# Decoder layer: cross-attention spread through the next batch's self-attention, ternary weights kept in DRAM, and new placement of the SBUF pools

A Trainium2 kernel in Tile, reviewed for correctness before it was run.

## The reference

~~~python
import numpy as np
import jax
import jax.numpy as jnp
def _softmax(x, axis=-1):
    return jax.nn.softmax(x, axis=axis)
def _gelu(x):
    return jax.nn.gelu(x, approximate=True)
def _silu(x):
    return jax.nn.silu(x)
def _sigmoid(x):
    return jax.nn.sigmoid(x)
def _layernorm(x, axis=-1, eps=1e-05):
    m = jnp.mean(x, axis=axis, keepdims=True)
    v = jnp.var(x, axis=axis, keepdims=True)
    return (x - m) / jnp.sqrt(v + eps)
def _scatter_add(tgt, idx, src, axis=0):
    return tgt.at[idx].add(src)
def _segment_sum(src, seg, n):
    return jax.ops.segment_sum(src, seg, n)
kernel_name = 'mk_decoder_preln_d1_seqx_r4_f5f559'
def setup_inputs(seed: int=0):
    np.random.seed(seed)
    _w = jnp.asarray
    def _rec_inputs():
        import jax
        import jax.numpy as jnp
        _rk = jax.random.key(seed)
        x = 7.22e-05 + 1 * jax.random.normal(jax.random.fold_in(_rk, 1), (4, 512, 512), jnp.float32)
        _lenS = 512 - jax.random.randint(jax.random.fold_in(_rk, 7), (4,), 0, max(1, 512 // 4) + 1, jnp.int32)
        _lenS2 = 512 - jax.random.randint(jax.random.fold_in(_rk, 8), (4,), 0, max(1, 512 // 4) + 1, jnp.int32)
        _ctx_2048P = jax.random.normal(jax.random.fold_in(_rk, 11), (4, 16, 512), jnp.float32)
        _ctx_2048c = jax.random.dirichlet(jax.random.fold_in(_rk, 511), 0.3 * jnp.ones((16,), jnp.float32), (4, 512))
        _ctx_2048t = jnp.einsum('bsk,bkd->bsd', _ctx_2048c, _ctx_2048P)
        _ctx_2048t = _ctx_2048t * jax.lax.rsqrt(jnp.mean(jnp.square(_ctx_2048t)) + 1e-12) * 0.953939
        ctx_2048 = 4.13588e-05 + 0.999923 * (_ctx_2048t + 0.3 * jax.random.normal(jax.random.fold_in(_rk, 611), (4, 512, 512), jnp.float32))
        return (x, ctx_2048)
    x, ctx_2048 = _rec_inputs()
    def _L0_attn_setup():
        import jax, jax.numpy as jnp
        import numpy as np
        import math
        N_Q = 128
        N_K = 128
        N_V = 128
        D_MODEL = 512
        N_HEADS = 16
        B, T = (8, 1024)
        key = jax.random.key(seed)
        ks = jax.random.split(key, 9)
        s = 0.02
        return {'x': jax.random.normal(ks[0], (B, T, D_MODEL), dtype=jnp.float32), 'Wq': jax.random.normal(ks[1], (D_MODEL, N_Q * N_HEADS), dtype=jnp.float32) * s, 'bq': jnp.zeros((N_Q * N_HEADS,), dtype=jnp.float32), 'Wk': jax.random.normal(ks[2], (D_MODEL, N_K * N_HEADS), dtype=jnp.float32) * s, 'bk': jnp.zeros((N_K * N_HEADS,), dtype=jnp.float32), 'Wv': jax.random.normal(ks[3], (D_MODEL, N_V * N_HEADS), dtype=jnp.float32) * s, 'bv': jnp.zeros((N_V * N_HEADS,), dtype=jnp.float32), 'Wo': jax.random.normal(ks[4], (N_V * N_HEADS, D_MODEL), dtype=jnp.float32) * s, 'bo': jnp.zeros((D_MODEL,), dtype=jnp.float32)}
    _L0_attn_all = _L0_attn_setup()
    _L0_attn_in = {k: v for k, v in _L0_attn_all.items() if k in ('Wq', 'bq', 'Wk', 'bk', 'Wv', 'bv', 'Wo', 'bo')}
    del _L0_attn_all
    def _L0_xattn_setup():
        import jax, jax.numpy as jnp
        import numpy as np
        N_HEAD = 8
        key = jax.random.key(seed)
        k1, k2, k3 = jax.random.split(key, 3)
        B, D, L = (4, 256, 512)
        q = jax.random.normal(k1, (B, D, L), dtype=jnp.float32)
        k = jax.random.normal(k2, (B, D, L), dtype=jnp.float32)
        v = jax.random.normal(k3, (B, D, L), dtype=jnp.float32)
        gamma = jnp.ones((), dtype=jnp.float32)
        return {'q': q, 'k': k, 'v': v, 'gamma': gamma}
    _L0_xattn_all = _L0_xattn_setup()
    _L0_xattn_in = {k: v for k, v in _L0_xattn_all.items() if k in ('gamma',)}
    del _L0_xattn_all
    def _L0_ffn_setup():
        import jax, jax.numpy as jnp
        import numpy as np
        D_MODEL = 512
        HIDDEN = int(2 * D_MODEL * 4 / 3)
        def ternary_quant(w):
            s = jnp.mean(jnp.abs(w))
            q = jnp.clip(jnp.round(w / s), -1.0, 1.0) * s
            return w + jax.lax.stop_gradient(q - w)
        key = jax.random.key(seed)
        k0, k1, k2, k3 = jax.random.split(key, 4)
        x = jax.random.normal(k0, (4, 1024, D_MODEL), dtype=jnp.float32)
        std_in = 1.0 / np.sqrt(D_MODEL)
        std_h = 1.0 / np.sqrt(HIDDEN)
        w1 = jax.random.uniform(k1, (HIDDEN, D_MODEL), jnp.float32, -std_in, std_in)
        w3 = jax.random.uniform(k2, (HIDDEN, D_MODEL), jnp.float32, -std_in, std_in)
        w2 = jax.random.uniform(k3, (D_MODEL, HIDDEN), jnp.float32, -std_h, std_h)
        return {'x': x, 'w1': w1, 'w3': w3, 'w2': w2}
    _L0_ffn_all = _L0_ffn_setup()
    _L0_ffn_in = {k: v for k, v in _L0_ffn_all.items() if k in ('w1', 'w3', 'w2')}
    del _L0_ffn_all
    return {'x': x, 'ctx_2048': ctx_2048, 'L0_attn_Wq': _L0_attn_in['Wq'], 'L0_attn_bq': _L0_attn_in['bq'], 'L0_attn_Wk': _L0_attn_in['Wk'], 'L0_attn_bk': _L0_attn_in['bk'], 'L0_attn_Wv': _L0_attn_in['Wv'], 'L0_attn_bv': _L0_attn_in['bv'], 'L0_attn_Wo': _L0_attn_in['Wo'], 'L0_attn_bo': _L0_attn_in['bo'], 'L0_xattn_gamma': _L0_xattn_in['gamma'], 'L0_ffn_w1': _L0_ffn_in['w1'], 'L0_ffn_w3': _L0_ffn_in['w3'], 'L0_ffn_w2': _L0_ffn_in['w2']}
def reference(x, ctx_2048, L0_attn_Wq, L0_attn_bq, L0_attn_Wk, L0_attn_bk, L0_attn_Wv, L0_attn_bv, L0_attn_Wo, L0_attn_bo, L0_xattn_gamma, L0_ffn_w1, L0_ffn_w3, L0_ffn_w2):
    import jax
    import jax.numpy as jnp
    def _L0_attn_ref(x, Wq, bq, Wk, bk, Wv, bv, Wo, bo):
        import jax, jax.numpy as jnp
        import numpy as np
        import math
        N_Q = 128
        N_K = 128
        N_V = 128
        D_MODEL = 512
        N_HEADS = 16
        B, T = (8, 1024)
        Bx, Tx, _ = x.shape
        q = (x @ Wq + bq).reshape(Bx, Tx, N_Q, N_HEADS)
        k = (x @ Wk + bk).reshape(Bx, Tx, N_K, N_HEADS)
        v = (x @ Wv + bv).reshape(Bx, Tx, N_V, N_HEADS)
        q = jnp.transpose(q, (0, 3, 2, 1))
        k = jnp.transpose(k, (0, 3, 1, 2))
        v = jnp.transpose(v, (0, 3, 2, 1))
        att = jax.nn.softmax(q @ k / math.sqrt(N_K), axis=-1)
        y = att @ v
        y = jnp.transpose(y, (0, 2, 1, 3)).reshape(Bx, -1, N_V * N_HEADS)
        return y @ Wo + bo
    def _L0_xattn_ref(q, k, v, gamma):
        import jax, jax.numpy as jnp
        import numpy as np
        N_HEAD = 8
        B, Dq, Lq = q.shape
        Dv, Lk = (v.shape[-2], v.shape[-1])
        h = N_HEAD
        dq = Dq // h
        dv = Dv // h
        qh = q.reshape(B, h, dq, Lq)
        kh = k.reshape(B, h, dq, Lk)
        vh = v.reshape(B, h, dv, Lk)
        scale = 1.0 / jnp.sqrt(jnp.asarray(dq, dtype=q.dtype))
        qk = jnp.einsum('bhdq,bhdl->bhql', qh, kh) * scale
        sm = jax.nn.softmax(qk, axis=-1)
        ret = jnp.einsum('bhql,bhdl->bhdq', sm, vh)
        ret = ret.reshape(B, Dv, Lq)
        return gamma * ret
    def _L0_ffn_ref(x, w1, w3, w2):
        import jax, jax.numpy as jnp
        import numpy as np
        D_MODEL = 512
        HIDDEN = int(2 * D_MODEL * 4 / 3)
        def ternary_quant(w):
            s = jnp.mean(jnp.abs(w))
            q = jnp.clip(jnp.round(w / s), -1.0, 1.0) * s
            return w + jax.lax.stop_gradient(q - w)
        w1q = ternary_quant(w1)
        w3q = ternary_quant(w3)
        w2q = ternary_quant(w2)
        h1 = jnp.einsum('bsd,hd->bsh', x, w1q)
        h3 = jnp.einsum('bsd,hd->bsh', x, w3q)
        g = jax.nn.silu(h1) * h3
        return jnp.einsum('bsh,dh->bsd', g, w2q)
    x = x + _L0_attn_ref(_layernorm(x, axis=-1), L0_attn_Wq, L0_attn_bq, L0_attn_Wk, L0_attn_bk, L0_attn_Wv, L0_attn_bv, L0_attn_Wo, L0_attn_bo)
    x = x + _L0_xattn_ref(_layernorm(x, axis=-1), ctx_2048, ctx_2048, L0_xattn_gamma)
    x = x + _L0_ffn_ref(_layernorm(x, axis=-1), L0_ffn_w1, L0_ffn_w3, L0_ffn_w2)
    return x
_drawn_inputs = setup_inputs
def setup_inputs(seed=0):
    import zlib
    import numpy as np
    out = dict(_drawn_inputs(seed))
    spreads = {'L0_attn_bq': (0.0, 0.388),
     'L0_attn_bk': (0.0, 0.385),
     'L0_attn_bv': (0.0, 0.8),
     'L0_attn_bo': (0.0, 0.1)}
    factors = {}
    for name, (base, spread) in spreads.items():
        noise = np.random.default_rng([zlib.crc32(name.encode()), seed]).standard_normal(out[name].shape)
        drawn = base * np.exp(spread * noise) if base else spread * noise
        out[name] = jnp.asarray(drawn.astype(out[name].dtype))
    for name, factor in factors.items():
        out[name] = (out[name] * factor).astype(out[name].dtype)
    return out
~~~

## The kernel before

This version passed the check below.

~~~python
import math
from contextlib import ExitStack
import concourse.bass as bass
import concourse.tile as tile
from concourse import mybir
from concourse.bass import ts
from concourse.masks import make_identity
from concourse._compat import with_exitstack
F32 = mybir.dt.float32
F32R = mybir.dt.float32r
BF16 = mybir.dt.bfloat16
I8 = mybir.dt.int8
AF = mybir.ActivationFunctionType
ALU = mybir.AluOpType
AX = mybir.AxisListType
P = 128
B, T, D = 4, 512, 512
NC = T // P
KC = D // P
DH = 128
NG, HG = 4, 4
GW = HG * DH
XD = 64
HID = int(2 * D * 4 / 3)
NHC = (HID + P - 1) // P
EPS = 1e-5
@with_exitstack
def decoder_layer_kernel(
    ctx: ExitStack,
    tc: tile.TileContext,
    x: bass.AP,
    kv: bass.AP,
    wq: bass.AP,
    wk: bass.AP,
    wv: bass.AP,
    bqkv: bass.AP,
    wo: bass.AP,
    bo: bass.AP,
    gamma: bass.AP,
    w1t: bass.AP,
    w3t: bass.AP,
    w2t: bass.AP,
    out: bass.AP,
):
    nc = tc.nc
    const = ctx.enter_context(tc.tile_pool(name="const", bufs=1))
    small = ctx.enter_context(tc.tile_pool(name="small", bufs=6))
    psum = ctx.enter_context(
        tc.tile_pool(name="psum", bufs=8, space=bass.MemoryType.PSUM)
    )
    def bank(name):
        return psum.tile([P, 512], F32, tag="bank", name=name)
    x_sb = const.tile([P, B, NC, D], F32, name="x_sb")
    def load_x(b):
        nc.sync.dma_start(x_sb[:, b, :, :], x[b].rearrange("(c p) d -> p c d", p=P))
    load_x(0)
    t8p = ExitStack()
    t8 = t8p.enter_context(tc.tile_pool(name="t8", bufs=1, side="right"))
    t1_8 = t8.tile([P, KC, HID], I8, name="t1_8")
    t3_8 = t8.tile([P, KC, HID], I8, name="t3_8")
    t2_8 = t8.tile([P, NHC, D], I8, name="t2_8")
    scales = {n: const.tile([P, 3], F32, name=f"scales_{n}") for n in ("w1", "w3", "w2")}
    ident = const.tile([P, P], F32, name="ident")
    make_identity(nc, ident)
    ones = const.tile([P, P], F32, name="ones")
    nc.vector.memset(ones, 1.0)
    eps = const.tile([P, 1], F32, name="eps")
    nc.vector.memset(eps, EPS)
    gam = const.tile([P, 1], F32, name="gam")
    def layernorm(b, tag, xn_of):
        mv = small.tile([P, NC, 2], F32, tag="mv", name=f"mv_{tag}_{b}")
        for c in range(NC):
            st = small.tile([P, 6], F32, tag="st", name=f"st_{tag}_{b}_{c}")
            nc.vector.bn_stats(st, x_sb[:, b, c, :])
            nc.vector.bn_aggr(mv[:, c, :], st)
        std = small.tile([P, NC], F32, tag="std", name=f"std_{tag}_{b}")
        nc.scalar.activation(
            std, mv[:, :, 1:2].rearrange("p c s -> p (c s)"), AF.Sqrt, bias=eps
        )
        rstd = small.tile([P, NC], F32, tag="rstd", name=f"rstd_{tag}_{b}")
        nc.vector.reciprocal(rstd, std)
        for c in range(NC):
            nc.vector.tensor_scalar(
                xn_of(c),
                x_sb[:, b, c, :],
                mv[:, c, 0:1],
                rstd[:, c : c + 1],
                ALU.subtract,
                ALU.mult,
            )
            yield c
    def transpose_blocks(dst, src, name, on_act):
        pt = bank(name)
        for k in range(4):
            nc.tensor.transpose(pt[:, ts(k, P)], src[:, ts(k, P)], ident)
        pv = pt.rearrange("p (k t) -> p k t", k=4)
        if on_act:
            nc.scalar.copy(dst, pv)
        else:
            nc.vector.tensor_copy(dst, pv)
    def split_halves(hi, lo, src, on_act):
        if on_act:
            nc.scalar.copy(hi, src)
        else:
            nc.gpsimd.tensor_copy(hi, src)
        nc.vector.tensor_tensor(lo, src, hi.bitcast(F32), ALU.subtract)
    with tc.tile_pool(name="a_x", bufs=4) as axp, tc.tile_pool(
        name="a_g", bufs=1
    ) as agp, tc.tile_pool(name="a_w", bufs=13) as awp, tc.tile_pool(
        name="a_u", bufs=17
    ) as aup, tc.tile_pool(name="a_y", bufs=6) as ayp, tc.tile_pool(
        name="a_m", bufs=5
    ) as amp, tc.tile_pool(name="a_work", bufs=2) as awk, tc.tile_pool(
        name="a_stage", bufs=2
    ) as ast, tc.tile_pool(name="a_dram", bufs=1, space=bass.MemoryType.DRAM) as adp:
        scale = 1.0 / math.sqrt(DH)
        bo_bc = agp.tile([P, D], F32, name="bo_bc")
        folded = {}
        turn = [0]
        def evict(dst, src):
            turn[0] += 1
            if turn[0] % 2:
                nc.scalar.copy(dst, src)
            else:
                nc.vector.tensor_copy(dst, src)
        half = (HID + 1) // 2
        def pieces_of(name):
            if name == "w2":
                rows = [(i, min(P, HID - i * P)) for i in range(NHC)]
                return [(w2t[i * P : i * P + r, :], t2_8[:r, i, :]) for i, r in rows]
            w, t = (w1t, t1_8) if name == "w1" else (w3t, t3_8)
            cols = (slice(0, half), slice(half, HID))
            return [(w[ts(k, P), c], t[:, k, c]) for k in range(KC) for c in cols]
        def staged(src, name):
            r, n = src.shape
            piece = ast.tile([P, half], F32, tag="stage", name=name)[:r, :n]
            nc.sync.dma_start(piece, src)
            return piece
        def quantize_steps(name):
            pieces = pieces_of(name)
            sums = small.tile([P, len(pieces)], F32, tag=f"sums_{name}", bufs=1, name=f"sums_{name}")
            nc.vector.memset(sums, 0.0)
            for i, (src, t) in enumerate(pieces):
                piece = staged(src, f"abs_{name}_{i}")
                nc.vector.tensor_reduce(
                    sums[: piece.shape[0], i : i + 1],
                    piece,
                    AX.X,
                    ALU.add,
                    apply_absolute_value=True,
                )
                yield
            col = small.tile([P, 1], F32, tag="col", name=f"col_{name}")
            nc.vector.reduce_sum(col, sums, axis=AX.X)
            tot = bank(f"tot_{name}")
            nc.tensor.matmul(tot[:, 0:1], lhsT=ones, rhs=col, start=True, stop=True)
            s = scales[name]
            for i, f in enumerate((0.5, -0.5, -1.0)):
                nc.vector.tensor_scalar(
                    s[:, i : i + 1], tot[:, 0:1], 1.0 / (HID * D), f, ALU.mult, ALU.mult
                )
            yield
            for i, (src, t) in enumerate(pieces):
                piece = staged(src, f"tern_{name}_{i}")
                r, n = t.shape
                above = ast.tile([P, half], BF16, tag="above", name=f"above_{name}_{i}")
                nc.vector.tensor_scalar(above[:r, :n], piece, s[:r, 0:1], None, ALU.is_gt)
                nc.vector.scalar_tensor_tensor(
                    t, piece, s[:r, 1:2], above[:r, :n], ALU.is_lt, ALU.subtract
                )
                yield
        def all_steps():
            for name in ("w1", "w3", "w2"):
                yield from quantize_steps(name)
        steps = all_steps()
        def load_rows(src, name):
            t = awp.tile([P, GW], F32, tag="w", name=name)
            nc.sync.dma_start(t, src)
            return t
        def load_w(b, g, j):
            w, n = ((wq, "wq"), (wk, "wk"), (wv, "wv"))[j]
            if b > 0:
                return [load_rows(folded[g, j][ts(k, P), :], f"{n}_{b}_{g}_{k}") for k in range(KC)]
            last = awk.tile([P, GW], F32, tag="last", name=f"{n}_last_{g}")
            nc.sync.dma_start(last, w[g][D - 1 : D, :].to_broadcast([P, GW]))
            kept = adp.tile([D, GW], F32, name=f"{n}_kept_{g}")
            folded[g, j] = kept
            chunks = []
            for k in range(KC):
                t = load_rows(w[g][ts(k, P), :], f"{n}_{b}_{g}_{k}")
                nc.vector.tensor_tensor(t, t, last, ALU.subtract)
                if k == KC - 1:
                    nc.sync.dma_start(t[P - 1 : P, :], bqkv[g : g + 1, ts(j, GW)])
                nc.sync.dma_start(kept[ts(k, P), :], t)
                chunks.append(t)
            return chunks
        def load_wo(b, h):
            return [
                load_rows(wo[h * T + c * P : h * T + (c + 1) * P, :], f"wo_{b}_{h}_{c}")
                for c in range(NC)
            ]
        def mm4(out, lhsT, rhs):
            for k in range(4):
                nc.tensor.matmul(out, lhsT=lhsT(k), rhs=rhs(k), start=(k == 0), stop=(k == 3))
        def normed(b):
            xs = [axp.tile([P, D], F32, tag="xn", name=f"xn_a_{b}_{c}") for c in range(NC)]
            for c in layernorm(b, "a", lambda c: xs[c]):
                nc.vector.memset(xs[c][:, D - 1 : D], 1.0)
            return xs
        def gram_upper(b, xs):
            G = agp.tile([P, KC, D], F32, tag="G", name=f"G_{b}")
            for m in range(KC):
                n = D - m * P
                pg = bank(f"pg_{b}_{m}")
                mm4(pg[:, :n], lambda c: xs[c][:, ts(m, P)], lambda c: xs[c][:, m * P :])
                evict(G[:, m, m * P :], pg[:, :n])
            return G
        def gram_lower(b, G):
            for rows in ((1, 2), (3,)):
                pt = bank(f"gt_{b}_{rows[0]}")
                n = 0
                for j in rows:
                    for i in range(j):
                        nc.tensor.transpose(pt[:, ts(n + i, P)], G[:, i, ts(j, P)], ident)
                    evict(G[:, j, : j * P], pt[:, n * P : (n + j) * P])
                    n += j
        def values_out(b, h, xs):
            w = load_wo(b, h)
            us = []
            for m in range(KC):
                pu = bank(f"pu_{b}_{h}_{m}")
                mm4(pu, lambda c: xs[c][:, ts(m, P)], lambda c: w[c])
                u = aup.tile([P, D], F32, tag="u", name=f"u_{b}_{h}_{m}")
                evict(u, pu)
                us.append(u)
            return us
        def keys_of(b, g, G):
            w = load_w(b, g, 1)
            ys = []
            for m in range(KC):
                py = bank(f"py_{b}_{g}_{m}")
                mm4(py, lambda e: G[:, e, ts(m, P)], lambda e: w[e])
                y = ayp.tile([P, GW], F32, tag="y", name=f"y_{b}_{g}_{m}")
                evict(y, py)
                ys.append(y)
            return ys
        def scores(b, g, ys):
            w = load_w(b, g, 0)
            sc = bank(f"sc_{b}_{g}")
            for h in range(HG):
                mm4(sc[:, ts(h, DH)], lambda k: w[k][:, ts(h, DH)], lambda k: ys[k][:, ts(h, DH)])
            nmax = small.tile([P, HG], F32, tag="nmax", name=f"nmax_{b}_{g}")
            nc.vector.reduce_max(nmax, sc.rearrange("p (h k) -> p h k", h=HG), axis=AX.X)
            nc.vector.tensor_scalar(nmax, nmax, -scale, None, ALU.mult)
            e = awk.tile([P, GW], F32, tag="e", name=f"e_{b}_{g}")
            den = small.tile([P, HG], F32, tag="den", name=f"den_{b}_{g}")
            for h in range(HG):
                nc.scalar.activation(
                    e[:, ts(h, DH)],
                    sc[:, ts(h, DH)],
                    AF.Exp,
                    bias=nmax[:, h : h + 1],
                    scale=scale,
                    accum_out=den[:, h : h + 1],
                )
            rden = small.tile([P, HG], F32, tag="rden", name=f"rden_{b}_{g}")
            nc.vector.reciprocal(rden, den)
            for h in range(HG):
                nc.vector.tensor_scalar(
                    e[:, ts(h, DH)], e[:, ts(h, DH)], rden[:, h : h + 1], None, ALU.mult
                )
            return e
        def values_of(b, g, us):
            w = load_w(b, g, 2)
            ms = []
            for h in range(HG):
                pm = bank(f"pm_{b}_{g}_{h}")
                mm4(pm, lambda k: w[k][:, ts(h, DH)], lambda k: us[h][k])
                m = amp.tile([P, D], F32, tag="m", name=f"m_{b}_{g}_{h}")
                evict(m, pm)
                ms.append(m)
            return ms
        def output(b, g, eT, ms):
            po = bank(f"po_{b}_{g}")
            for h in range(HG):
                nc.tensor.matmul(
                    po, lhsT=eT[:, h, :], rhs=ms[h], start=(h == 0), stop=(h == HG - 1)
                )
            ao = awk.tile([P, D], F32, tag="ao", name=f"ao_{b}_{g}")
            nc.vector.tensor_tensor(ao, po, bo_bc, ALU.add)
            for c in range(NC):
                nc.gpsimd.dma_start(
                    out=x_sb[g : P : NG, b, c, :],
                    in_=ao[ts(c, P // NG), :],
                    accum_op=ALU.add,
                )
        xs = normed(0)
        waiting = None
        for b in range(B):
            G = gram_upper(b, xs)
            if waiting:
                output(*waiting)
                waiting = None
            us = [values_out(b, 0, xs)]
            gram_lower(b, G)
            us += [values_out(b, h, xs) for h in range(1, HG)]
            if b == 0:
                nc.sync.dma_start(bo_bc, bo.to_broadcast([P, D]))
                nc.sync.dma_start(gam, gamma.to_broadcast([P, 1]))
            if b + 1 < B:
                load_x(b + 1)
            for g in range(NG):
                ys = keys_of(b, g, G)
                if waiting:
                    output(*waiting)
                e = scores(b, g, ys)
                if b > 0:
                    for _ in range(5):
                        next(steps, None)
                ms = values_of(b, g, us)
                eT = awk.tile([P, HG, DH], F32, tag="eT", name=f"eT_{b}_{g}")
                transpose_blocks(eT, e, f"pe_{b}_{g}", True)
                waiting = (b, g, eT, ms)
                if g == 2 and b + 1 < B:
                    xs = normed(b + 1)
        output(*waiting)
        for _ in steps:
            pass
    fw = ctx.enter_context(tc.tile_pool(name="f_w", bufs=1))
    t1 = fw.tile([P, KC, HID], F32R, name="t1")
    t3 = fw.tile([P, KC, HID], F32R, name="t3")
    t2 = fw.tile([P, NHC, D], F32R, name="t2")
    with tc.tile_pool(name="c_in", bufs=2) as cin, tc.tile_pool(
        name="c_p", bufs=6
    ) as cpp, tc.tile_pool(name="c_pt", bufs=3) as cpt:
        xscale = 1.0 / math.sqrt(XD)
        def prepare(b):
            keys = cin.tile([P, NC, T], F32, tag="keys", name=f"keys_{b}")
            nc.sync.dma_start(keys, kv[b].rearrange("(c p) l -> p c l", p=P))
            vals = cin.tile([P, NC, D], F32, tag="vals", name=f"vals_{b}")
            qs = cin.tile([P, NC, D], F32, tag="qs", name=f"qs_{b}")
            for _ in layernorm(b, "c", lambda c: qs[:, c, :]):
                pass
            for c in range(NC):
                transpose_blocks(vals[:, :, ts(c, P)], keys[:, c, :], f"vt_{b}_{c}", c % 2)
            return qs, keys, vals
        pts = {}
        def softmax_rows(b, c, m):
            qs, keys, _ = inputs[b]
            scs = []
            for j in range(2):
                sc = bank(f"xs_{b}_{c}_{m}_{j}")
                rows = slice(j * XD, (j + 1) * XD)
                nc.tensor.matmul(
                    sc, lhsT=qs[rows, c, ts(m, P)], rhs=keys[rows, c, :], start=True, stop=True
                )
                scs.append(sc)
            nmax = small.tile([P, 2], F32, tag="xnmax", name=f"xnmax_{b}_{c}_{m}")
            for j in range(2):
                nc.vector.reduce_max(nmax[:, j : j + 1], scs[j], axis=AX.X)
            nc.vector.tensor_scalar(nmax, nmax, -xscale, None, ALU.mult)
            den = small.tile([P, 2], F32, tag="xden", name=f"xden_{b}_{c}_{m}")
            ps = []
            for j in range(2):
                p = cpp.tile([P, T], F32, tag="p", name=f"p_{b}_{c}_{m}_{j}")
                nc.scalar.activation(
                    p,
                    scs[j],
                    AF.Exp,
                    bias=nmax[:, j : j + 1],
                    scale=xscale,
                    accum_out=den[:, j : j + 1],
                )
                ps.append(p)
            rden = small.tile([P, 2], F32, tag="xrden", name=f"xrden_{b}_{c}_{m}")
            nc.vector.reciprocal(rden, den)
            for j in range(2):
                nc.vector.tensor_scalar(ps[j], ps[j], rden[:, j : j + 1], None, ALU.mult)
            return ps
        def finish_rows(b, c, m, ps):
            if m == 0:
                pts[b, c] = [
                    cpt.tile([P, NC, T], F32, tag="pt", name=f"pt_{b}_{c}_{j}") for j in range(2)
                ]
            pt = pts[b, c]
            for j in range(2):
                transpose_blocks(pt[j][:, :, ts(m, P)], ps[j], f"xp_{b}_{c}_{m}_{j}", j or m % 2)
            if m < NC - 1:
                return
            vals = inputs[b][2]
            po = bank(f"xo_{b}_{c}")
            for l in range(NC):
                for j in range(2):
                    rows = slice(j * XD, (j + 1) * XD)
                    nc.tensor.matmul(
                        po[rows, :],
                        lhsT=vals[:, l, c * P + j * XD : c * P + (j + 1) * XD],
                        rhs=pt[j][:, l, :],
                        start=(l == 0),
                        stop=(l == NC - 1),
                    )
            nc.vector.scalar_tensor_tensor(
                x_sb[:, b, c, :], po, gam, x_sb[:, b, c, :], ALU.mult, ALU.add
            )
            del pts[b, c]
        inputs = {0: prepare(0)}
        def widen():
            for t, t_8, n in ((t1, t1_8, KC), (t3, t3_8, KC), (t2, t2_8, NHC - 1)):
                for k in range(n):
                    nc.gpsimd.tensor_copy(t[:, k, :], t_8[:, k, :])
                    yield
            rest = HID - (NHC - 1) * P
            nc.gpsimd.tensor_copy(t2[:rest, NHC - 1, :], t2_8[:rest, NHC - 1, :])
        steps = widen()
        waiting = []
        for b in range(B):
            for c in range(NC):
                for m in range(NC):
                    waiting.append((b, c, m, softmax_rows(b, c, m)))
                    if len(waiting) > 2:
                        finish_rows(*waiting.pop(0))
                    next(steps, None)
                if c == 1 and b + 1 < B:
                    inputs[b + 1] = prepare(b + 1)
        for unit in waiting:
            finish_rows(*unit)
        for _ in steps:
            pass
    t8p.close()
    with tc.tile_pool(name="f_x", bufs=2) as fx, tc.tile_pool(
        name="f_g", bufs=26
    ) as fg, tc.tile_pool(name="f_work", bufs=2) as fwk:
        def prepare_ffn(b):
            halves = [
                fx.tile([P, KC, T], F32R, tag=f"fx{n}", name=f"fx{n}_{b}") for n in ("h", "l")
            ]
            xn = {}
            def xn_of(c):
                xn[c] = fwk.tile([P, D], F32, tag="xn", name=f"xn_f_{b}_{c}")
                return xn[c]
            for c in layernorm(b, "f", xn_of):
                pt = bank(f"xt_f_{b}_{c}")
                for k in range(KC):
                    nc.tensor.transpose(pt[:, ts(k, P)], xn[c][:, ts(k, P)], ident)
                pv = pt.rearrange("p (k t) -> p k t", k=KC)
                split_halves(halves[0][:, :, ts(c, P)], halves[1][:, :, ts(c, P)], pv, True)
            return halves
        fxT = prepare_ffn(0)
        for b in range(B):
            g = []
            for i in range(NHC):
                r = min(P, HID - i * P)
                hs = []
                for t, n in ((t1, "h1"), (t3, "h3")):
                    ph = bank(f"{n}_{b}_{i}")
                    for k in range(KC):
                        for j in range(2):
                            nc.tensor.matmul(
                                ph[:r, :],
                                lhsT=t[:, k, i * P : i * P + r],
                                rhs=fxT[j][:, k, :],
                                start=(k == 0 and j == 0),
                                stop=(k == KC - 1 and j == 1),
                            )
                    hs.append(ph)
                sl = fwk.tile([P, T], F32, tag="sl", name=f"sl_{b}_{i}")
                nc.scalar.activation(
                    sl[:r, :], hs[0][:r, :], AF.Silu, scale=scales["w1"][:r, 2:3]
                )
                gf = fwk.tile([P, T], F32, tag="gf", name=f"gf_{b}_{i}")
                nc.vector.scalar_tensor_tensor(
                    gf[:r, :], hs[1][:r, :], scales["w3"][:r, 2:3], sl[:r, :], ALU.mult, ALU.mult
                )
                gh = fg.tile([P, T], F32R, tag="g", name=f"gh_{b}_{i}")
                gl = fg.tile([P, T], F32R, tag="g", name=f"gl_{b}_{i}")
                split_halves(gh[:r, :], gl[:r, :], gf[:r, :], i % 2)
                g.append((gh, gl))
            if b + 1 < B:
                fxT = prepare_ffn(b + 1)
            for c in range(NC):
                py = bank(f"y_{b}_{c}")
                for i in range(NHC):
                    r = min(P, HID - i * P)
                    for j in range(2):
                        nc.tensor.matmul(
                            py,
                            lhsT=g[i][j][:r, ts(c, P)],
                            rhs=t2[:r, i, :],
                            start=(i == 0 and j == 0),
                            stop=(i == NHC - 1 and j == 1),
                        )
                y = fwk.tile([P, D], F32, tag="y", name=f"yo_{b}_{c}")
                nc.vector.scalar_tensor_tensor(
                    y, py, scales["w2"][:, 2:3], x_sb[:, b, c, :], ALU.mult, ALU.add
                )
                nc.sync.dma_start(out[b, ts(c, P), :], y)
def kernel(**inputs):
    import numpy as np
    import concourse.bacc as _bacc
    import concourse.tile as _tile
    from concourse.bass_utils import run_bass_kernel_spmd as _run
    def heads_first(w):
        w = np.asarray(w).reshape(-1, DH, NG, HG)
        return np.ascontiguousarray(w.transpose(2, 0, 3, 1).reshape(NG, -1, GW))
    given = {k: np.asarray(v) for k, v in inputs.items()}
    biases = [heads_first(given[f"L0_attn_b{c}"]) for c in "qkv"]
    laid = {
        "x": given["x"],
        "kv": given["ctx_2048"],
        "wq": heads_first(given["L0_attn_Wq"]),
        "wk": heads_first(given["L0_attn_Wk"]),
        "wv": heads_first(given["L0_attn_Wv"]),
        "bqkv": np.concatenate(biases, axis=1).reshape(NG, 3 * GW),
        "wo": given["L0_attn_Wo"],
        "bo": given["L0_attn_bo"].reshape(1, D),
        "gamma": given["L0_xattn_gamma"].reshape(1, 1),
        "w1t": given["L0_ffn_w1"].T,
        "w3t": given["L0_ffn_w3"].T,
        "w2t": given["L0_ffn_w2"].T,
    }
    nc = _bacc.Bacc("TRN2", target_bir_lowering=False, num_devices=1)
    arrays, args = {}, []
    for name, a in laid.items():
        a = np.ascontiguousarray(a)
        arrays[f"in_{name}_dram"] = a
        args.append(
            nc.dram_tensor(
                f"in_{name}_dram", a.shape, mybir.dt.from_np(a.dtype), kind="ExternalInput"
            ).ap()
        )
    args.append(nc.dram_tensor("out_0_dram", (B, T, D), F32, kind="ExternalOutput").ap())
    with _tile.TileContext(nc) as tc:
        decoder_layer_kernel(tc, *args)
    r = _run(nc, [arrays], core_ids=[0])
    return r.results[0]["out_0_dram"]
~~~

## The change

The change overlaps phases that used to run one after another. Cross-attention of batch b-1 becomes a generator whose steps are issued between the matmul groups of batch b's self-attention, so the engines have independent work to fill gaps. The ternary weights go out to DRAM tiles instead of resident int8 tiles, and are loaded into the float32r weight tiles while the last cross-attention runs. The pools are resized and reordered so everything fits, and the FFN prepares its next batch's input midway through the current one.

~~~diff
--- before.py
+++ after.py
@@ -8,9 +8,8 @@
 from concourse._compat import with_exitstack
 F32 = mybir.dt.float32
 F32R = mybir.dt.float32r
 BF16 = mybir.dt.bfloat16
-I8 = mybir.dt.int8
 AF = mybir.ActivationFunctionType
 ALU = mybir.AluOpType
 AX = mybir.AxisListType
 P = 128
@@ -53,14 +52,14 @@
     x_sb = const.tile([P, B, NC, D], F32, name="x_sb")
     def load_x(b):
         nc.sync.dma_start(x_sb[:, b, :, :], x[b].rearrange("(c p) d -> p c d", p=P))
     load_x(0)
-    t8p = ExitStack()
-    t8 = t8p.enter_context(tc.tile_pool(name="t8", bufs=1, side="right"))
-    t1_8 = t8.tile([P, KC, HID], I8, name="t1_8")
-    t3_8 = t8.tile([P, KC, HID], I8, name="t3_8")
-    t2_8 = t8.tile([P, NHC, D], I8, name="t2_8")
     scales = {n: const.tile([P, 3], F32, name=f"scales_{n}") for n in ("w1", "w3", "w2")}
+    dram = ctx.enter_context(tc.tile_pool(name="kept", bufs=1, space=bass.MemoryType.DRAM))
+    kept_t = {
+        n: dram.tile(list(w.shape), F32, name=f"t_{n}")
+        for n, w in (("w1", w1t), ("w3", w3t), ("w2", w2t))
+    }
     ident = const.tile([P, P], F32, name="ident")
     make_identity(nc, ident)
     ones = const.tile([P, P], F32, name="ones")
     nc.vector.memset(ones, 1.0)
@@ -103,17 +102,119 @@
             nc.scalar.copy(hi, src)
         else:
             nc.gpsimd.tensor_copy(hi, src)
         nc.vector.tensor_tensor(lo, src, hi.bitcast(F32), ALU.subtract)
+    cpools = ctx.enter_context(ExitStack())
+    cin = cpools.enter_context(tc.tile_pool(name="c_in", bufs=1, side="right"))
+    cpp = cpools.enter_context(tc.tile_pool(name="c_p", bufs=6, side="right"))
+    cpt = cpools.enter_context(tc.tile_pool(name="c_pt", bufs=2, side="right"))
+    xscale = 1.0 / math.sqrt(XD)
+    def prepare(b):
+        keys = cin.tile([P, NC, T], F32, tag="keys", name=f"keys_{b}")
+        nc.sync.dma_start(keys, kv[b].rearrange("(c p) l -> p c l", p=P))
+        vals = cin.tile([P, NC, D], F32, tag="vals", name=f"vals_{b}")
+        qs = cin.tile([P, NC, D], F32, tag="qs", name=f"qs_{b}")
+        for _ in layernorm(b, "c", lambda c: qs[:, c, :]):
+            pass
+        for c in range(NC):
+            transpose_blocks(vals[:, :, ts(c, P)], keys[:, c, :], f"vt_{b}_{c}", c % 2)
+        return qs, keys, vals
+    pts = {}
+    def softmax_rows(b, c, m):
+        qs, keys, _ = inputs[b]
+        scs = []
+        for j in range(2):
+            sc = bank(f"xs_{b}_{c}_{m}_{j}")
+            rows = slice(j * XD, (j + 1) * XD)
+            nc.tensor.matmul(
+                sc, lhsT=qs[rows, c, ts(m, P)], rhs=keys[rows, c, :], start=True, stop=True
+            )
+            scs.append(sc)
+        nmax = small.tile([P, 2], F32, tag="xnmax", name=f"xnmax_{b}_{c}_{m}")
+        for j in range(2):
+            nc.vector.reduce_max(nmax[:, j : j + 1], scs[j], axis=AX.X)
+        nc.vector.tensor_scalar(nmax, nmax, -xscale, None, ALU.mult)
+        den = small.tile([P, 2], F32, tag="xden", name=f"xden_{b}_{c}_{m}")
+        ps = []
+        for j in range(2):
+            p = cpp.tile([P, T], F32, tag="p", name=f"p_{b}_{c}_{m}_{j}")
+            nc.scalar.activation(
+                p,
+                scs[j],
+                AF.Exp,
+                bias=nmax[:, j : j + 1],
+                scale=xscale,
+                accum_out=den[:, j : j + 1],
+            )
+            ps.append(p)
+        rden = small.tile([P, 2], F32, tag="xrden", name=f"xrden_{b}_{c}_{m}")
+        nc.vector.reciprocal(rden, den)
+        for j in range(2):
+            nc.vector.tensor_scalar(ps[j], ps[j], rden[:, j : j + 1], None, ALU.mult)
+        return ps
+    def finish_rows(b, c, m, ps):
+        if m == 0:
+            pts[b, c] = [
+                cpt.tile([P, NC, T], F32, tag="pt", name=f"pt_{b}_{c}_{j}") for j in range(2)
+            ]
+        pt = pts[b, c]
+        for j in range(2):
+            transpose_blocks(pt[j][:, :, ts(m, P)], ps[j], f"xp_{b}_{c}_{m}_{j}", j or m % 2)
+        if m < NC - 1:
+            return
+        vals = inputs[b][2]
+        po = bank(f"xo_{b}_{c}")
+        for l in range(NC):
+            for j in range(2):
+                rows = slice(j * XD, (j + 1) * XD)
+                nc.tensor.matmul(
+                    po[rows, :],
+                    lhsT=vals[:, l, c * P + j * XD : c * P + (j + 1) * XD],
+                    rhs=pt[j][:, l, :],
+                    start=(l == 0),
+                    stop=(l == NC - 1),
+                )
+        nc.vector.scalar_tensor_tensor(
+            x_sb[:, b, c, :], po, gam, x_sb[:, b, c, :], ALU.mult, ALU.add
+        )
+        del pts[b, c]
+    inputs = {}
+    CROSS_STEPS = 2 * NC * NC + 3
+    def cross(b):
+        inputs[b] = prepare(b)
+        yield
+        waiting = []
+        for c in range(NC):
+            for m in range(NC):
+                waiting.append((b, c, m, softmax_rows(b, c, m)))
+                yield
+                if len(waiting) > 2:
+                    finish_rows(*waiting.pop(0))
+                yield
+        for unit in waiting:
+            finish_rows(*unit)
+            yield
+    class Side:
+        def __init__(self, steps=(), n=0, of=1):
+            self.steps, self.n, self.of, self.done = iter(steps), n, of, 0
+        def tick(self):
+            self.done += 1
+            while self.n and self.n * self.done > self.of * self.taken:
+                self.taken += 1
+                next(self.steps, None)
+        taken = 0
+        def rest(self):
+            for _ in self.steps:
+                pass
     with tc.tile_pool(name="a_x", bufs=4) as axp, tc.tile_pool(
         name="a_g", bufs=1
-    ) as agp, tc.tile_pool(name="a_w", bufs=13) as awp, tc.tile_pool(
-        name="a_u", bufs=17
+    ) as agp, tc.tile_pool(name="a_w", bufs=12) as awp, tc.tile_pool(
+        name="a_u", bufs=16
     ) as aup, tc.tile_pool(name="a_y", bufs=6) as ayp, tc.tile_pool(
         name="a_m", bufs=5
     ) as amp, tc.tile_pool(name="a_work", bufs=2) as awk, tc.tile_pool(
         name="a_stage", bufs=2
-    ) as ast, tc.tile_pool(name="a_dram", bufs=1, space=bass.MemoryType.DRAM) as adp:
+    ) as ast:
         scale = 1.0 / math.sqrt(DH)
         bo_bc = agp.tile([P, D], F32, name="bo_bc")
         folded = {}
         turn = [0]
@@ -125,13 +226,13 @@
                 nc.vector.tensor_copy(dst, src)
         half = (HID + 1) // 2
         def pieces_of(name):
             if name == "w2":
-                rows = [(i, min(P, HID - i * P)) for i in range(NHC)]
-                return [(w2t[i * P : i * P + r, :], t2_8[:r, i, :]) for i, r in rows]
-            w, t = (w1t, t1_8) if name == "w1" else (w3t, t3_8)
+                rows = [slice(i * P, min(i * P + P, HID)) for i in range(NHC)]
+                return [(w2t[r, :], kept_t["w2"][r, :]) for r in rows]
+            w, t = (w1t if name == "w1" else w3t), kept_t[name]
             cols = (slice(0, half), slice(half, HID))
-            return [(w[ts(k, P), c], t[:, k, c]) for k in range(KC) for c in cols]
+            return [(w[ts(k, P), c], t[ts(k, P), c]) for k in range(KC) for c in cols]
         def staged(src, name):
             r, n = src.shape
             piece = ast.tile([P, half], F32, tag="stage", name=name)[:r, :n]
             nc.sync.dma_start(piece, src)
@@ -165,10 +266,11 @@
                 r, n = t.shape
                 above = ast.tile([P, half], BF16, tag="above", name=f"above_{name}_{i}")
                 nc.vector.tensor_scalar(above[:r, :n], piece, s[:r, 0:1], None, ALU.is_gt)
                 nc.vector.scalar_tensor_tensor(
-                    t, piece, s[:r, 1:2], above[:r, :n], ALU.is_lt, ALU.subtract
-                )
+                    piece, piece, s[:r, 1:2], above[:r, :n], ALU.is_lt, ALU.subtract
+                )
+                nc.sync.dma_start(t, piece)
                 yield
         def all_steps():
             for name in ("w1", "w3", "w2"):
                 yield from quantize_steps(name)
@@ -182,9 +284,9 @@
             if b > 0:
                 return [load_rows(folded[g, j][ts(k, P), :], f"{n}_{b}_{g}_{k}") for k in range(KC)]
             last = awk.tile([P, GW], F32, tag="last", name=f"{n}_last_{g}")
             nc.sync.dma_start(last, w[g][D - 1 : D, :].to_broadcast([P, GW]))
-            kept = adp.tile([D, GW], F32, name=f"{n}_kept_{g}")
+            kept = dram.tile([D, GW], F32, name=f"{n}_kept_{g}")
             folded[g, j] = kept
             chunks = []
             for k in range(KC):
                 t = load_rows(w[g][ts(k, P), :], f"{n}_{b}_{g}_{k}")
@@ -232,8 +334,9 @@
                 mm4(pu, lambda c: xs[c][:, ts(m, P)], lambda c: w[c])
                 u = aup.tile([P, D], F32, tag="u", name=f"u_{b}_{h}_{m}")
                 evict(u, pu)
                 us.append(u)
+                side.tick()
             return us
         def keys_of(b, g, G):
             w = load_w(b, g, 1)
             ys = []
@@ -242,8 +345,9 @@
                 mm4(py, lambda e: G[:, e, ts(m, P)], lambda e: w[e])
                 y = ayp.tile([P, GW], F32, tag="y", name=f"y_{b}_{g}_{m}")
                 evict(y, py)
                 ys.append(y)
+                side.tick()
             return ys
         def scores(b, g, ys):
             w = load_w(b, g, 0)
             sc = bank(f"sc_{b}_{g}")
@@ -278,8 +382,9 @@
                 mm4(pm, lambda k: w[k][:, ts(h, DH)], lambda k: us[h][k])
                 m = amp.tile([P, D], F32, tag="m", name=f"m_{b}_{g}_{h}")
                 evict(m, pm)
                 ms.append(m)
+                side.tick()
             return ms
         def output(b, g, eT, ms):
             po = bank(f"po_{b}_{g}")
             for h in range(HG):
@@ -296,8 +401,9 @@
                 )
         xs = normed(0)
         waiting = None
         for b in range(B):
+            side = Side(cross(b - 1), CROSS_STEPS, 3 * 16) if b else Side()
             G = gram_upper(b, xs)
             if waiting:
                 output(*waiting)
                 waiting = None
@@ -322,115 +428,32 @@
                 transpose_blocks(eT, e, f"pe_{b}_{g}", True)
                 waiting = (b, g, eT, ms)
                 if g == 2 and b + 1 < B:
                     xs = normed(b + 1)
+            side.rest()
         output(*waiting)
         for _ in steps:
             pass
-    fw = ctx.enter_context(tc.tile_pool(name="f_w", bufs=1))
+    fw = ctx.enter_context(tc.tile_pool(name="f_w", bufs=1, reuse_waits="tile"))
     t1 = fw.tile([P, KC, HID], F32R, name="t1")
     t3 = fw.tile([P, KC, HID], F32R, name="t3")
     t2 = fw.tile([P, NHC, D], F32R, name="t2")
-    with tc.tile_pool(name="c_in", bufs=2) as cin, tc.tile_pool(
-        name="c_p", bufs=6
-    ) as cpp, tc.tile_pool(name="c_pt", bufs=3) as cpt:
-        xscale = 1.0 / math.sqrt(XD)
-        def prepare(b):
-            keys = cin.tile([P, NC, T], F32, tag="keys", name=f"keys_{b}")
-            nc.sync.dma_start(keys, kv[b].rearrange("(c p) l -> p c l", p=P))
-            vals = cin.tile([P, NC, D], F32, tag="vals", name=f"vals_{b}")
-            qs = cin.tile([P, NC, D], F32, tag="qs", name=f"qs_{b}")
-            for _ in layernorm(b, "c", lambda c: qs[:, c, :]):
-                pass
-            for c in range(NC):
-                transpose_blocks(vals[:, :, ts(c, P)], keys[:, c, :], f"vt_{b}_{c}", c % 2)
-            return qs, keys, vals
-        pts = {}
-        def softmax_rows(b, c, m):
-            qs, keys, _ = inputs[b]
-            scs = []
-            for j in range(2):
-                sc = bank(f"xs_{b}_{c}_{m}_{j}")
-                rows = slice(j * XD, (j + 1) * XD)
-                nc.tensor.matmul(
-                    sc, lhsT=qs[rows, c, ts(m, P)], rhs=keys[rows, c, :], start=True, stop=True
-                )
-                scs.append(sc)
-            nmax = small.tile([P, 2], F32, tag="xnmax", name=f"xnmax_{b}_{c}_{m}")
-            for j in range(2):
-                nc.vector.reduce_max(nmax[:, j : j + 1], scs[j], axis=AX.X)
-            nc.vector.tensor_scalar(nmax, nmax, -xscale, None, ALU.mult)
-            den = small.tile([P, 2], F32, tag="xden", name=f"xden_{b}_{c}_{m}")
-            ps = []
-            for j in range(2):
-                p = cpp.tile([P, T], F32, tag="p", name=f"p_{b}_{c}_{m}_{j}")
-                nc.scalar.activation(
-                    p,
-                    scs[j],
-                    AF.Exp,
-                    bias=nmax[:, j : j + 1],
-                    scale=xscale,
-                    accum_out=den[:, j : j + 1],
-                )
-                ps.append(p)
-            rden = small.tile([P, 2], F32, tag="xrden", name=f"xrden_{b}_{c}_{m}")
-            nc.vector.reciprocal(rden, den)
-            for j in range(2):
-                nc.vector.tensor_scalar(ps[j], ps[j], rden[:, j : j + 1], None, ALU.mult)
-            return ps
-        def finish_rows(b, c, m, ps):
-            if m == 0:
-                pts[b, c] = [
-                    cpt.tile([P, NC, T], F32, tag="pt", name=f"pt_{b}_{c}_{j}") for j in range(2)
-                ]
-            pt = pts[b, c]
-            for j in range(2):
-                transpose_blocks(pt[j][:, :, ts(m, P)], ps[j], f"xp_{b}_{c}_{m}_{j}", j or m % 2)
-            if m < NC - 1:
-                return
-            vals = inputs[b][2]
-            po = bank(f"xo_{b}_{c}")
-            for l in range(NC):
-                for j in range(2):
-                    rows = slice(j * XD, (j + 1) * XD)
-                    nc.tensor.matmul(
-                        po[rows, :],
-                        lhsT=vals[:, l, c * P + j * XD : c * P + (j + 1) * XD],
-                        rhs=pt[j][:, l, :],
-                        start=(l == 0),
-                        stop=(l == NC - 1),
-                    )
-            nc.vector.scalar_tensor_tensor(
-                x_sb[:, b, c, :], po, gam, x_sb[:, b, c, :], ALU.mult, ALU.add
-            )
-            del pts[b, c]
-        inputs = {0: prepare(0)}
-        def widen():
-            for t, t_8, n in ((t1, t1_8, KC), (t3, t3_8, KC), (t2, t2_8, NHC - 1)):
-                for k in range(n):
-                    nc.gpsimd.tensor_copy(t[:, k, :], t_8[:, k, :])
-                    yield
-            rest = HID - (NHC - 1) * P
-            nc.gpsimd.tensor_copy(t2[:rest, NHC - 1, :], t2_8[:rest, NHC - 1, :])
-        steps = widen()
-        waiting = []
-        for b in range(B):
-            for c in range(NC):
-                for m in range(NC):
-                    waiting.append((b, c, m, softmax_rows(b, c, m)))
-                    if len(waiting) > 2:
-                        finish_rows(*waiting.pop(0))
-                    next(steps, None)
-                if c == 1 and b + 1 < B:
-                    inputs[b + 1] = prepare(b + 1)
-        for unit in waiting:
-            finish_rows(*unit)
-        for _ in steps:
-            pass
-    t8p.close()
-    with tc.tile_pool(name="f_x", bufs=2) as fx, tc.tile_pool(
-        name="f_g", bufs=26
-    ) as fg, tc.tile_pool(name="f_work", bufs=2) as fwk:
+    def load_ternary():
+        for t, n in ((t1, "w1"), (t3, "w3")):
+            for k in range(KC):
+                nc.sync.dma_start(t[:, k, :].bitcast(F32), kept_t[n][ts(k, P), :])
+                yield
+        for i in range(NHC):
+            r = min(P, HID - i * P)
+            nc.sync.dma_start(t2[:r, i, :].bitcast(F32), kept_t["w2"][i * P : i * P + r, :])
+            yield
+    side = Side(load_ternary(), 2 * KC + NHC, CROSS_STEPS // 2)
+    for _ in cross(B - 1):
+        side.tick()
+    side.rest()
+    with tc.tile_pool(name="f_x", bufs=2, reuse_waits="tile") as fx, tc.tile_pool(
+        name="f_work", bufs=2, reuse_waits="tile"
+    ) as fwk, tc.tile_pool(name="f_g", bufs=26, reuse_waits="tile") as fg:
         def prepare_ffn(b):
             halves = [
                 fx.tile([P, KC, T], F32R, tag=f"fx{n}", name=f"fx{n}_{b}") for n in ("h", "l")
             ]
@@ -445,8 +468,10 @@
                 pv = pt.rearrange("p (k t) -> p k t", k=KC)
                 split_halves(halves[0][:, :, ts(c, P)], halves[1][:, :, ts(c, P)], pv, True)
             return halves
         fxT = prepare_ffn(0)
+        cpools.close()
+        nextT = None
         for b in range(B):
             g = []
             for i in range(NHC):
                 r = min(P, HID - i * P)
@@ -474,10 +499,10 @@
                 gh = fg.tile([P, T], F32R, tag="g", name=f"gh_{b}_{i}")
                 gl = fg.tile([P, T], F32R, tag="g", name=f"gl_{b}_{i}")
                 split_halves(gh[:r, :], gl[:r, :], gf[:r, :], i % 2)
                 g.append((gh, gl))
-            if b + 1 < B:
-                fxT = prepare_ffn(b + 1)
+                if i == NHC // 2 and b + 1 < B:
+                    nextT = prepare_ffn(b + 1)
             for c in range(NC):
                 py = bank(f"y_{b}_{c}")
                 for i in range(NHC):
                     r = min(P, HID - i * P)
@@ -493,8 +518,9 @@
                 nc.vector.scalar_tensor_tensor(
                     y, py, scales["w2"][:, 2:3], x_sb[:, b, c, :], ALU.mult, ALU.add
                 )
                 nc.sync.dma_start(out[b, ts(c, P), :], y)
+            fxT = nextT
 def kernel(**inputs):
     import numpy as np
     import concourse.bacc as _bacc
     import concourse.tile as _tile
~~~

## The check

The check is the build for the chip, then a run in the instruction-level simulator with its race detector on. The run must end, and the outputs must be finite and agree with the reference within bounds. The ways it can end:

A. it passes
B. a data race: two accesses to the same memory (SBUF, PSUM or DRAM) that nothing orders, a PSUM bank conflict among them
C. a semaphore race: a wait that different increments can meet, or an increment or clear that is not ordered with a wait and can change what the wait sees
D. deadlock or hang: instructions wait on each other for ever, whether the build finds the cycle, the simulator stops, or the run times out
E. NaN or inf turns up in an output or on the way
F. wrong values: finite, but they differ from the reference by more than the check allows
G. a read of memory that was never written or still holds another tile's data, or an access out of bounds
H. the build refuses the kernel: no space, an operand or instruction that the hardware rules do not allow, or a check of the builder such as low-precision accumulation
I. the chip stops the program with an error

## The review, before the run

**Step counts.** `cross` yields 1 + 2·16 + 2 = 35 times, which equals `CROSS_STEPS = 2 * NC * NC + 3`. Each batch ticks 16 times in each of `values_out`, `keys_of` and `values_of`, which is the 48 given as `3 * 16`. `side.rest()` drains any remainder before the next `Side` is built. Quantization has 17 + 17 + 23 = 57 steps against 60 calls. `load_ternary` has 4 + 4 + 11 = 19, and `side.rest()` finishes it.

**Order on `x_sb`.** The last attention output of batch b-1 is issued after `gram_upper(b, xs)` and before the first tick, which lies in `values_out`. `prepare(b-1)` therefore follows all accumulating DMAs into that batch. The final `output(*waiting)` precedes `cross(B - 1)`. `gam` is loaded during b = 0 and first used during b = 1. Safe.

**Slots.** A slot hang here needs a first write that waits for a tile whose last access comes in the same instruction or later in the code.
- `keys`, `vals` and `qs` have one slot each. `cross(b)` starts only after `cross(b-1)` is drained. Safe.
- `p`: two waiting units plus a new one make 6 tiles in 6 slots. The extra yield between softmax and finish adds none.
- `pt`: the two old tiles are last read by the `po` matmuls before the next `m == 0`. Two slots suffice.
- `u`: 16 live in 16 slots; the next batch's first write follows `values_of(b, 3, us)`.
- `w`: 4 live of 12. `m`: 4 of 5. `g`: 22 of 26.
- `fxh`/`fxl`: current plus `nextT`, 2 of 2. `fxT = nextT` runs after the last reader.
- `bank`: every tick comes after the `evict` of its bank, and a cross step holds two score banks at most.

**PSUM groups.** `po[rows, :]` still uses partitions 0–63 and 64–127. These are separate quadrants, so the interleaved `start` flags do not clear each other, as the Trainium skill's PSUM page describes. Unchanged from the passing version.

**DRAM round trip.** The in-place `scalar_tensor_tensor` writes `piece`, and `nc.sync.dma_start(t, piece)` stores it. Both are tracked tiles, so the stage slot waits for the store. Reads by `kept_t[n][ts(k, P), :]` cover two column halves written earlier; the dependency tracking already served the stores and loads of `folded`. The last w2 block is 85 rows on both store and load, and the matmuls slice `[:r]`. No unwritten bytes are read.

**Numerics.** The values −1, 0 and 1 are exact in fp32 and float32r. The sign convention and `scales[...][:, 2:3]` are unchanged.

**Space, attention phase.** Per partition: const 33,952, small 2,240, left `a_*` pools 122,944, right `c_*` pools 24,576 + 12,288 + 16,384 = 53,248. The sum is 212,384 against about 212,800 (about 208 KiB). It fits with about 400 bytes spare.

**Space, FFN phase.** const + small + `f_w` (66,240) + `f_x` (32,768) + `f_work` (16,384) = 151,584. With the right side still open this is 204,832, which fits. `f_g` needs 53,248 more, so it fits only once `cpools.close()` has run. It is opened earlier, but its first tile comes after the close. It is last in the stack, so only it overlaps the old `c_*` bytes. If space were claimed at opening, the build would refuse it.

**Float32r load.** `t1[:, k, :].bitcast(F32)` makes the sync-queue load a plain fp32 copy. That avoids a cast, which the Trainium skill's DMA page reserves for GpSimd-issued DMAs. The remaining doubt is whether a builder rule wants these float32r matmul operands to come from a float32r-writing instruction. The old `widen` did write that dtype.

**Least trusted.** The FFN pool placement together with `reuse_waits="tile"`, then the bitcast load. The placement and the bitcast load are build questions. The order of pools appears chosen for exactly this layout, and no data-flow fault was found.

Chances: A 0.62, B 0.06, C 0.01, D 0.05, E 0.01, F 0.02, G 0.03, H 0.19, I 0.01.

Forecast: A

## The result

The version was refused by the build.

~~~text
ValueError: Not enough space for pool "f_g" with 52 kb per partition, max_allocated=0 in MemoryType.SB. There was 7.8125 kb per partition left
  Pool allocated at kernel.py:455
  line 559, in kernel: decoder_layer_kernel(tc, *args)
~~~

## The repair

A later version passed the same check. Against the failing version:

~~~diff
--- before.py
+++ after.py
@@ -446,31 +446,32 @@
             r = min(P, HID - i * P)
             nc.sync.dma_start(t2[:r, i, :].bitcast(F32), kept_t["w2"][i * P : i * P + r, :])
             yield
+    fx = ctx.enter_context(tc.tile_pool(name="f_x", bufs=2, reuse_waits="tile"))
+    fwk = ctx.enter_context(tc.tile_pool(name="f_work", bufs=2, reuse_waits="tile"))
+    def prepare_ffn(b):
+        halves = [
+            fx.tile([P, KC, T], F32R, tag=f"fx{n}", name=f"fx{n}_{b}") for n in ("h", "l")
+        ]
+        xn = {}
+        def xn_of(c):
+            xn[c] = fwk.tile([P, D], F32, tag="xn", name=f"xn_f_{b}_{c}")
+            return xn[c]
+        for c in layernorm(b, "f", xn_of):
+            pt = bank(f"xt_f_{b}_{c}")
+            for k in range(KC):
+                nc.tensor.transpose(pt[:, ts(k, P)], xn[c][:, ts(k, P)], ident)
+            pv = pt.rearrange("p (k t) -> p k t", k=KC)
+            split_halves(halves[0][:, :, ts(c, P)], halves[1][:, :, ts(c, P)], pv, True)
+        return halves
     side = Side(load_ternary(), 2 * KC + NHC, CROSS_STEPS // 2)
-    for _ in cross(B - 1):
+    for i, _ in enumerate(cross(B - 1)):
         side.tick()
+        if i == CROSS_STEPS // 2:
+            fxT = prepare_ffn(0)
     side.rest()
-    with tc.tile_pool(name="f_x", bufs=2, reuse_waits="tile") as fx, tc.tile_pool(
-        name="f_work", bufs=2, reuse_waits="tile"
-    ) as fwk, tc.tile_pool(name="f_g", bufs=26, reuse_waits="tile") as fg:
-        def prepare_ffn(b):
-            halves = [
-                fx.tile([P, KC, T], F32R, tag=f"fx{n}", name=f"fx{n}_{b}") for n in ("h", "l")
-            ]
-            xn = {}
-            def xn_of(c):
-                xn[c] = fwk.tile([P, D], F32, tag="xn", name=f"xn_f_{b}_{c}")
-                return xn[c]
-            for c in layernorm(b, "f", xn_of):
-                pt = bank(f"xt_f_{b}_{c}")
-                for k in range(KC):
-                    nc.tensor.transpose(pt[:, ts(k, P)], xn[c][:, ts(k, P)], ident)
-                pv = pt.rearrange("p (k t) -> p k t", k=KC)
-                split_halves(halves[0][:, :, ts(c, P)], halves[1][:, :, ts(c, P)], pv, True)
-            return halves
-        fxT = prepare_ffn(0)
-        cpools.close()
-        nextT = None
+    cpools.close()
+    nextT = None
+    with tc.tile_pool(name="f_g", bufs=26, reuse_waits="tile") as fg:
         for b in range(B):
             g = []
             for i in range(NHC):
~~~

## Why

The build refuses because `f_g` is opened while the cross-attention pools still hold their space. The failing version opens it in one `with` statement together with `f_x` and `f_work`: `) as fwk, tc.tile_pool(name="f_g", bufs=26, reuse_waits="tile") as fg:`. Counting down from the repair's hunk header puts that text on line 455, the line the message names. Only inside that block come `fxT = prepare_ffn(0)` and then `cpools.close()`. At the opening, `c_in`, `c_p` and `c_pt` are therefore still live on the right side.

The arithmetic gives the tool's figures, per partition:

- `f_g`: 26 buffers of 512 fp32 values, 26 × 2,048 = 53,248 bytes, the 52 kb in the message.
- Left side before `f_g`: const 33,952, small 2,240, `f_w` 66,240, `f_x` 32,768, `f_work` 16,384, together 151,584.
- Right side: `c_in` 24,576, `c_p` 12,288, `c_pt` 16,384, together 53,248.

The two sides sum to 204,832. Against 208 KiB (212,992 bytes) that leaves 8,160. The tool reports 7.8125 kb, which is 8,000 bytes. The 160 bytes between them, perhaps a reserve, are not identified by what is printed. With the right side released, about 60 kb would have been free and 52 kb would have fitted. The number in the message is thus the room with `c_*` still open, so the later close did not count for a pool opened before it.

The repair moves `cpools.close()` ahead of `with tc.tile_pool(name="f_g", bufs=26, reuse_waits="tile") as fg:`, so `f_g` is opened with the right side empty. This cures the fault: use in the FFN phase becomes 151,584 + 53,248 = 204,832, and no check is weakened. To let the close come first, with the first FFN input prepared during cross-attention, `f_x` and `f_work` become separate pools entered through `ctx`, opened before the last `cross(B - 1)`. They fitted beside `c_*` already.

Calling `prepare_ffn(0)` at `if i == CROSS_STEPS // 2:` has nothing to do with space. It moves the first FFN preparation into the middle of the last cross-attention. Batch 0's rows of `x_sb` are finished by then, because `cross(0)` was drained during batch 1. The body of `prepare_ffn` is only moved.

A smaller repair would keep `f_x` and `f_work` in the `with`, call `prepare_ffn(0)` and `cpools.close()` as before, and open `f_g` in a nested `with` after them (not run).

The 52 kb depends on tile shapes, and the opening line passes `bufs` but no tile size, so the size was learned from the `g` tiles. The printed text shows that the error was raised inside the call `decoder_layer_kernel(tc, *args)`, but not at which step of it. The failing version never ran. The DRAM copy of the ternary weights, the bitcast loads, `reuse_waits="tile"` and the interleaved cross-attention all stand unchanged in the version that passed.

## On a chip

Nothing reaches the chip, since the build stops before a program exists. The limit behind the refusal is real: the Trainium skill's SBUF page gives about 208 KiB usable per partition on trn2. Nothing shown says what would happen if the overlap were allowed, though in the code every `g` tile is requested after the last cross-attention step has been issued.

## The review in hindsight

The review found the exact spot and did the right sum, then chose the wrong letter. It wrote that `f_g` "fits only once `cpools.close()` has run", and even "If space were claimed at opening, the build would refuse it." It then passed the code on "It is opened earlier, but its first tile comes after the close." That took the placement of a whole pool to be settled no earlier than its first tile, which it did not check.

The kernel before the change held a hint. It ran `t8p.close()` before the `with` that opened `f_g`. Its FFN pools, with `const` and `small`, came to the same 204,832 bytes, and the int8 tiles took about 16.2 kb more, so they could not have stayed open. The changed code gave up that order.

"The order of pools appears chosen for exactly this layout" took the layout as its own proof. With an arithmetic overrun of about 45,000 bytes resting on one unverified rule, 0.19 for H was too low. The findings on step counts, slots, PSUM quadrants and the DRAM round trip are consistent with the later version, which kept nearly all of those lines and passed.

## What to carry to other kernels

When a change moves SBUF pools, add up every pool still open, on both sides, at each line that opens a new one. Here, releasing a pool after that line did not make room for the new pool, even though none of its tiles was requested until after the release. Do not apply the rule for when a tile gets its slot to the placement of its pool. If a sum fits only by overlapping an older pool, close the older pool, after the last use of its tiles, before opening the new one.
